# A change to a kernel

A Trainium2 kernel in raw Bass. Each change is traced through the code before it is run; then its result is given, and at the end why.

## The inputs

From the reference program:

~~~python
kernel_name = 'mk_seq_preln_d1_jaxref_r8_7ce3b1'
~~~

The reference program's inputs, by name, type and shape:

~~~text
L0_attn_x: float32 [4, 1024, 128]
L0_attn_Wqkv: float32 [128, 384]
L0_attn_Wout: float32 [128, 128]
L0_ffn_group_centroids: float32 [8, 128]
L0_ffn_expert_centroids: float32 [32, 128]
L0_ffn_bias: float32 [32]
L0_ffn_wg: float32 [32, 128, 256]
L0_ffn_wu: float32 [32, 128, 256]
L0_ffn_wd: float32 [32, 256, 128]
L0_ffn_sg: float32 [128, 256]
L0_ffn_su: float32 [128, 256]
L0_ffn_sd: float32 [256, 128]
~~~

## The kernel

This version passes the check below. Parts that the changes do not touch are left out, as marked.

~~~python
from collections import namedtuple
from contextlib import ExitStack
import concourse.bass as bass
from concourse import mybir
F32 = mybir.dt.float32
F32R = mybir.dt.float32r
BF16 = mybir.dt.bfloat16
U32 = mybir.dt.uint32
ALU = mybir.AluOpType
ACT = mybir.ActivationFunctionType
AX = mybir.AxisListType
P = 128
H, DH, WIN = 16, 8, 64
HALF = DH // 2
STRIP = 64
NS = P // STRIP
NG = H // NS
# ... lines 18 to 21 left out
PW = 2 * P
NX = 4
NU = PW // P * H // 4
NEG = -1e30
NE, NGR, TOPG, TOPK = 32, 8, 4, 4
EPG = NE // NGR
FF = 256
EPS = 1e-5
# ... lines 30 to 32 left out
def constants(N, T):
# ... lines 34 to 45 left out
    fields = {
# ... lines 47 to 54 left out
        "first": np.tile(np.arange(NE) * (cap // P), (P, 1)),
# ... lines 56 to 60 left out
    at, where = 0, {}
# ... lines 62 to 65 left out
def block_kernel(nc, x, w_qkv, w_out, group_c, expert_c, bias, w_g, w_u, w_d, s_g, s_u, s_d, const, out, where, cap):
    BT, T, D = x.shape
    N = BT * T
    NT = N // P
# ... lines 70 to 72 left out
    ROW = D + 2
    OOB = float(1 << 20)
    QK_SCALE = float(DH) ** -0.5
    CH = cap // 2
    TAB = where["cos"][0]
# ... lines 78 to 83 stand in the diff
    NFILL = 4
    assert all(n * ST >= PW * k for k, n in enumerate(FILL_ROWS[:3])) and cap <= 3 * PW
    assert D == P and cap % P == 0 and NT % 2 == 0 and H * DH == D and T % PW == 0 and T // PW == NX
    x_v = x.rearrange("b (t p) d -> p (b t) d", p=P)
    out_v = out.rearrange("b (t p) d -> p (b t) d", p=P)
    slots_d = nc.dram_tensor("expert_slots", [NSLOT, ROW], F32, kind="Internal").ap()
    pairs_d = nc.dram_tensor("pair_results", [N * TOPK, D], F32, kind="Internal").ap()
    q_d = nc.dram_tensor("rotated_queries", [NP, NPART, DH, NS, NG * PW], BF16, kind="Internal").ap()
    k_d = nc.dram_tensor("rotated_keys", [NP, NPART, DH, NS, NG * (WIN + PW)], BF16, kind="Internal").ap()
    slots_v = slots_d.rearrange("(e p j) c -> e p (j c)", p=P, j=ST)
    pairs_v = pairs_d.rearrange("(p t k) d -> t p (k d)", p=P, k=TOPK)
    with ExitStack() as ctx:
        def sb(name, shape, dt=F32, stack=None):
            return (stack or ctx).enter_context(nc.sbuf_tensor(name, shape, dt))
# ... lines 98 to 101 left out
        x_all = sb("x_all", [P, NT, D])
        xT_all = sb("xT_all", [P, WIN + N])
        xfT_all = xT_all[:, WIN:WIN + N]
        cst = sb("cst", [P, TAB])
        def field(name):
            at, n = where[name]
            return cst[:, at:at + n]
        ident = field("ident")
        numbers = field("numbers")
        pair = field("pair")
        wqkv = sb("wqkv", [P, 3 * D])
        wp = sb("wp", [P, 2, D])
        wsw = sb("wsw", [P, 2, D])
        wout = sb("wout", [P, D])
# ... lines 116 to 120 left out
        pick = sb("pick", [P, NG, P], BF16)
        mT = sb("mT", [P, PW], BF16)
        cent = sb("cent", [NGR + NE, D])
        cent_sq = sb("cent_sq", [NGR + NE, D])
# ... lines 125 to 140 stand in the diff
        rr = sb("rr", [P, 2, PW])
        r1 = sb("r1", [P, 2, PW])
        parts = sb("parts", [P, 2, 3, 2, WIN + PW], BF16)
        tabs = sb("tabs", [P, 2, T])
        mx = sb("mx", [P, 2, NS, NG])
        mp = sb("mp", [P, 2, NS, STRIP], BF16)
        pvT = sb("pvT", [P, 2, 512])
        rec = sb("rec", [P, 2, H])
        on = sb("on", [P, 2, D])
        oT = sb("oT", [P, PW])
        xfe = sb("xfe", [P, NB, 2, TOPK, ROW])
        sc = sb("sc", [P, 2, NGR + NE])
# ... lines 153 to 156 left out
        geq = sb("geq", [P, 2, NGR, TOPG])
        gsel = sb("gsel", [P, 2, NGR])
        gpen = sb("gpen", [P, 2, NGR])
# ... lines 160 to 170 left out
        sidx = sb("sidx", [P, NB, 2, TOPK], U32)
        sgw = sb("sgw", [P, FF])
        suw = sb("suw", [P, FF])
        sdw = sb("sdw", [P, 2, D])
        wgu = sb("wgu", [P, 2, 2, FF])
        wdn = sb("wdn", [P, 2, 2, D])
        fill = sb("fill", [P, ST, ROW])
        zero = sb("zero", [P, TOPK * D])
# ... lines 179 to 181 left out
        with ExitStack() as attention_only:
            qS = sb("qS", [P, NX, NG, PW], BF16, attention_only)
            kS = sb("kS", [P, NX, NG, WIN + PW], BF16, attention_only)
            pt = sb("pt", [P, NU, 512], F32, attention_only)
            vals = sb("vals", [P, 2, 2, 2, H, 32], F32, attention_only)
        wgu_parts = sb("wgu_parts", [P, 2, 2, 2, FF], F32R)
        xgT_parts = sb("xgT_parts", [P, 2, 2, cap], F32R)
        hact = sb("hact", [P, 2, 2, cap])
        sact = sb("sact", [P, 2, 2, 512])
# ... lines 191 to 201 stand in the diff
        S = namedtuple("Semaphores", names)(*[sem(n) for n in names])
        strips = [sem(f"strips{b}") for b in range(NX)]
        filled = [sem(f"filled{b}") for b in range(len(FILL_ROWS) - 1)]
        dispatched = [sem(f"dispatched{b}") for b in range(NB)]
# ... lines 206 to 210 left out
        def wait(eng, s, value):
            if not (isinstance(value, int) and value < 1):
                eng.wait_ge(s, value)
        def hold(eng):
            eng.nop(nofuse=True)
# ... lines 216 to 233 left out
                step(tile_of(m // 2, m % 2) if m < end else None,
                     tile_of((m - 1) // 2, (m - 1) % 2) if m > start else None)
        block = ctx.enter_context(nc.Block())
        @block.sync
# ... lines 238 to 247 stand in the diff
            def load_wdn(e, c):
                sp.dma_start(wdn[:, c], w_d[e].rearrange("(h p) n -> p h n", p=P)).then_inc(wdn_arrived[c], 16)
            def load_slots(e, c):
                sp.dma_start(xg[:, c].rearrange("p j c -> p (j c)"), slots_v[e]).then_inc(xg_arrived[c], 16)
            def zero_pairs():
                per = NT // NZERO
                for i in range(NZERO):
                    sp.dma_start(pairs_d.rearrange("(p t k) d -> p t (k d)", p=P, k=TOPK)[:, i * per:(i + 1) * per],
                                 zero[:, :].unsqueeze(1).broadcast_to([P, per, TOPK * D])).then_inc(S.zeroed, 16)
            def fill_slots(part, first, last):
                per = NE // NFILL
                lo, hi = FILL_ROWS[part:part + 2]
                for i in range(first, last):
                    sp.dma_start(slots_v[i * per:(i + 1) * per, lo:hi].rearrange("e p c -> p e c"),
                                 fill[lo:hi, :, :].rearrange("p j c -> p (j c)").unsqueeze(1)
                                 .broadcast_to([hi - lo, per, ST * ROW])).then_inc(filled[part], 16)
            def write_part(m, a):
                for w, (to, (first, step, count), lead) in enumerate(((q_d, Q_SLOTS[a], WIN), (k_d, K_SLOTS[a], 0))):
                    if w and a == 0:
                        sp.wait_ge(S.key_lead, m + 1)
                    rows = to[m, first:first + step * (count - 1) + 1:step].rearrange("n d s (g t) -> (d s g) n t", g=NG)
                    sp.dma_start(rows, parts[:, m % 2, a, w, lead:].unsqueeze(1)
                                 .broadcast_to([P, count, WIN + PW - lead])).then_inc(S.qk_written, 16)
            sp.wait_ge(S.fill_done, 3)
            fill_slots(0, 0, 2)
            sp.wait_ge(S.strip_fill, 2)
            for m in range(NP):
                sp.wait_ge(S.split_hi, m + 1)
                write_part(m, 0)
                sp.wait_ge(S.split_mid, m + 1)
                write_part(m, 1)
                sp.wait_ge(S.split_lo, m + 1)
# ... lines 280 to 285 stand in the diff
                                     given[m, :, :, s].rearrange("r d t -> (r d) t")).then_inc(strips[m % NX], 16)
                if m < 2:
                    fill_slots(0, 2 + m, 3 + m)
                elif m < 2 * len(FILL_ROWS) - 2:
                    fill_slots(m // 2, m % 2 * 2, m % 2 * 2 + 2)
                if m == NX:
                    sp.dma_start(sgw[:, :], s_g).then_inc(S.w_loaded, 16)
                    sp.dma_start(suw[:, :], s_u).then_inc(S.w_loaded, 16)
                    sp.dma_start(sdw[:, :, :], s_d.rearrange("(c p) n -> p c n", c=2)).then_inc(S.w_loaded, 16)
# ... lines 295 to 297 left out
            sp.wait_ge(S.zero_done, 1)
            zero_pairs()
            for b in range(NB):
                sp.wait_ge(dispatched[b], 16 * 2 * TOPK * len(range(b, NP, NB)))
            for e in range(2):
                load_slots(e, e)
            def reload(e, c):
                sp.wait_ge(S.xgT_done, 2 * (e - 1))
                sp.wait_ge(S.ypair_ready, e - 1)
                load_slots(e, c)
                sp.wait_ge(S.wgu_lo, e - 1)
                load_wgu(e, c)
            def reload_down(e, c):
                sp.wait_ge(S.down_done, e - 1)
# ... lines 312 to 320 left out
            for b in range(2):
                sp.wait_ge(y_sent[b], 16 * ST * (NE // 2))
            sp.wait_ge(S.zeroed, 16 * NZERO)
            pairs_in = pairs_d.rearrange("(p t k) d -> p t (k d)", p=P, k=TOPK)
            def load_results(q):
                c = q % (NR // 2)
                sp.dma_start(results[c].rearrange("p t k d -> p (t k d)"),
# ... lines 328 to 330 left out
            for q in range(NR // 2, NT // 2):
                sp.wait_ge(S.comb_step, CSTEPS * (q - NR // 2 + 1))
                load_results(q)
        @block.gpsimd
# ... lines 335 to 347 stand in the diff
                    g.indirect_dma_start(
                        out=slots_d, out_offset=bass.IndirectOffsetOnAxis(ap=sidx[:, m % NB, j, k:k + 1], axis=0),
                        in_=xfe[:, m % NB, j, k, :], in_offset=None, bounds_check=NSLOT - 1,
                        oob_is_err=False).then_inc(dispatched[m % NB], 16)
                def paced(maxima_done):
# ... lines 353 to 373 stand in the diff
                    if z is not None:
                        pool.wait_ge(S.pos_read, z + 1)
                        hold(pool)
                    dispatch(y, 1, 1)
                    paced(4)
                    dispatch(y, 1, 2)
                    if f is not None:
# ... lines 381 to 392 stand in the diff
                    hold(pool)
# ... lines 394 to 400 stand in the diff
                        pool.wait_ge(S.xn_ready, 2 * n + 2)
                        hold(pool)
                    dispatch(z, 0, 2)
                    paced(8)
                    dispatch(z, 0, 3)
                    if p is None:
# ... lines 407 to 415 stand in the diff
                pool.wait_ge(S.yidx_ready, e + 1)
                for j in range(ST):
                    if j == 3 and more:
                        pool.wait_ge(S.h_mul, 4 * e + 8)
                    pool.wait_ge(S.y_evac, ST * e + (j + 1))
                    hold(pool)
                    g.indirect_dma_start(
                        out=pairs_d, out_offset=bass.IndirectOffsetOnAxis(ap=yidx[:, c, j:j + 1], axis=0),
                        in_=yout[:, c, j, :], in_offset=None, bounds_check=N * TOPK - 1,
# ... lines 425 to 431 left out
        def _(act):
            a = nc.scalar
            act.dma_start(wqkv[:, :], w_qkv).then_inc(S.wqkv_loaded, 16)
            act.dma_start(cent[0:NGR, :], group_c).then_inc(S.cent_loaded, 16)
            act.dma_start(cent[NGR:NGR + NE, :], expert_c).then_inc(S.cent_loaded, 16)
            act.dma_start(wout[:, :], w_out).then_inc(S.attn_w_loaded, 16)
            act.dma_start(bias_b[:, :], bias.rearrange("(o e) -> o e", o=1).broadcast_to([P, NE]))\
               .then_inc(S.attn_w_loaded, 16)
            act.wait_ge(S.cent_loaded, 32)
            a.activation(cent_sq[:, :], cent[:, :], ACT.Square, accum_out=cent_n[:, 0:1]).then_inc(S.cent_sum, 1)
            act.wait_ge(S.const_loaded, 16)
            a.copy(vals[:, :, :, :, :, :].rearrange("p x j b h c -> p (x j b h c)"),
                   field("zero").broadcast_to([P, 2 * 2 * 2 * H * 32])).then_inc(S.vals_zero, 1)
            def step(n, f, p, s, w, r, z):
                def exponentials(j, c):
                    if s is not None:
                        wait(act, S.pv_done, 2 * (s - 1) + (j + 1))
                        for st in range(NS):
                            u = 4 * j + NS * c + st
                            act.wait_ge(S.p2_scores, NU * s + (u + 1))
                            a.activation(pt[:, u], bank[2 + st][:, :], ACT.Exp, scale=QK_SCALE).then_inc(S.exp_done, 1)
                def values_out(m, j):
                    if m is not None:
                        act.wait_ge(S.pv_done, 2 * m + (j + 1))
                        wait(act, S.pvT_done, 2 * m - 1 + j)
                        a.copy(pvT[:, j], bank[6][:, :]).then_inc(S.pv_evac, 1)
                def middle():
                    if f is not None:
                        act.wait_ge(S.split_rest, f + 1)
                        a.copy(parts[:, f % 2, 1, :, WIN:], r1[:, :, :]).then_inc(S.split_mid, 1)
                values_out(w, 1)
# ... lines 463 to 469 stand in the diff
                    for j in range(2):
                        a.activation(ex4[:, j], ed4[:, j], ACT.Exp, accum_out=exs[:, j:j + 1]).then_inc(S.gate_exp, 1)
                exponentials(0, 1)
                if w is not None:
                    act.wait_ge(S.oT_done, w + 1)
                    a.copy(oT[:, :], bank[7][:, 0:PW]).then_inc(S.oT_evac, 1)
                if f is not None:
                    lead = parts[:, f % 2, :, 1, 0:WIN]
                    wait(act, S.qk_written, 16 * 6 * (f - 1))
                    if f % NX:
                        act.wait_ge(S.split_lo, f)
                        a.copy(lead, parts[:, 1 - f % 2, :, 1, PW:]).then_inc(S.key_lead, 1)
                    else:
                        a.copy(lead, field("zero").unsqueeze(2).broadcast_to([P, 3, WIN])).then_inc(S.key_lead, 1)
                    act.wait_ge(S.rope_sum, f + 1)
                    wait(act, S.qk_written, 16 * 6 * (f - 1))
                    a.copy(parts[:, f % 2, 0, :, WIN:], rr[:, :, :]).then_inc(S.split_hi, 1)
# ... lines 487 to 496 stand in the diff
                values_out(s, 0)
                if r is not None:
                    act.wait_ge(S.xfT_done, r + 1)
                    a.copy(xfT_all[:, r * PW:(r + 1) * PW], bank[5][:, 0:PW]).then_inc(S.xfT_evac, 1)
                exponentials(1, 0)
                if p is not None:
                    act.wait_ge(S.v_done, p + 1)
                    if p == 0:
                        act.wait_ge(S.vals_zero, 1)
                        act.wait_ge(S.fills, 3)
                    wait(act, S.pv_done, 2 * (p - 1))
                    new = bank[4][:, 0:PW].rearrange("p (j h d) -> p j h d", j=2, h=H)
                    b = p % 2
                    a.copy(vals[:, b, :, 1, :, 0:DH], new).then_inc(S.v_evac, 1)
                    a.copy(vals[WIN:P, b, :, 0, :, 0:DH], new[0:WIN]).then_inc(S.v_evac, 1)
                    a.copy(vals[0:WIN, b, 1, 0, :, 0:DH], new[WIN:P, 0]).then_inc(S.v_evac, 1)
                    if p:
                        act.wait_ge(S.v_evac, 3 * p)
                        a.copy(vals[0:WIN, b, 0, 0, :, 0:DH], vals[WIN:P, 1 - b, 1, 1, :, 0:DH]).then_inc(S.v_prev, 1)
                if s is not None:
                    middle()
                if f == 1:
                    a.copy(pick[:, :, :], field("head_rows").unsqueeze(2).broadcast_to([P, NG, P])).then_inc(S.pick_cast, 1)
# ... lines 520 to 532 left out
            def expert_step(en, e, ed):
# ... lines 534 to 545 left out
                if ed is not None:
# ... lines 547 to 550 left out
                    for j in range(ST):
                        a.activation(yout[:, ed.b, j], bank[6 + j // 4][:, j % 4 * D:(j % 4 + 1) * D], ACT.Copy,
                                     scale=ypair[:, ed.b, j, 1:2]).then_inc(S.y_evac, 1)
# ... lines 554 to 562 left out
        def _(pe):
# ... lines 564 to 566 left out
            def step(n, f, p, s, w, r, z):
                def first_scores(j, c):
# ... lines 569 to 583 left out
                    for i in range(4):
                        for st in range(NS):
                            rows = slice(STRIP * st, STRIP * (st + 1))
                            for hb in range(2):
                                at = j * P + hb * WIN
                                last = mm(bank[st][hb * WIN:(hb + 1) * WIN, i * P:(i + 1) * P],
# ... lines 590 to 594 left out
                def second_scores(j, c):
# ... lines 596 to 613 left out
                    for i in range(4):
                        for hb in range(2):
                            for st in range(NS):
                                rows = slice(STRIP * st, STRIP * (st + 1))
                                at = j * P + hb * WIN
                                last = mm(bank[2 + st][:, i * P + hb * WIN:i * P + (hb + 1) * WIN],
# ... lines 620 to 624 left out
                def weighted_values(m, j, c):
# ... lines 626 to 629 left out
                    for i in range(0, 4, 2):
                        for hb in range(2):
                            for ii in (i, i + 1):
                                for st in range(NS):
# ... lines 634 to 636 left out
                                    last = mm(bank[6][32 * (h % 4):32 * (h % 4 + 1), to:to + WIN],
# ... lines 638 to 641 left out
                def norm_turned():
# ... lines 643 to 646 left out
                    for j in range(2):
                        last = nc.tensor.transpose(bank[5][:, j * P:(j + 1) * P], xn[:, j], ident)
                    last.then_inc(S.xnT_done, 1)
                def projection_swapped():
# ... lines 651 to 653 left out
                    for c in range(2):
                        last = mm(bank[5][:, c * PW:(c + 1) * PW], wsw[:, c], xT_all[:, WIN + f * PW:WIN + (f + 1) * PW],
                                  start=True, stop=True)
                    last.then_inc(S.proj_done, 1)
                def projection():
# ... lines 659 to 663 left out
                    for c in range(2):
                        last = mm(bank[4][:, c * PW:(c + 1) * PW], wp[:, c], xT_all[:, WIN + f * PW:WIN + (f + 1) * PW],
# ... lines 666 to 683 left out
                if w is not None:
# ... lines 685 to 687 left out
                    for j in range(2):
                        for q in range(4):
                            last = nc.tensor.transpose(bank[6 + j][:, q * P:(q + 1) * P], pvT[:, j, q * P:(q + 1) * P],
# ... lines 691 to 711 left out
                if w is not None:
                    pe.wait_ge(S.onorm, w + 1)
                    for j in range(2):
                        last = nc.tensor.transpose(bank[7][:, j * P:(j + 1) * P], on[:, j], ident)
# ... lines 716 to 723 left out
                if w is not None:
                    pe.wait_ge(S.oT_evac, w + 1)
                    for j in range(2):
                        last = mm(bank[7][:, PW + j * D:PW + (j + 1) * D], oT[:, j * P:(j + 1) * P], wout[:, :],
                                  start=True, stop=True)
                    last.then_inc(S.wout_done, 1)
                if r is not None:
# ... lines 731 to 735 left out
                    for j in range(2):
                        last = nc.tensor.transpose(bank[5][:, j * P:(j + 1) * P], xfe[:, r % NB, j, 0, 0:D], ident)
# ... lines 738 to 740 left out
                if p is not None:
# ... lines 742 to 746 left out
                    for j in range(2):
                        at = WIN + p * PW + j * P
                        last = mm(bank[4][:, j * D:(j + 1) * D], xT_all[:, at:at + P], wqkv[:, 2 * D:3 * D],
# ... lines 750 to 753 left out
                if r is not None:
                    pe.wait_ge(S.xfT_evac, r + 1)
                    for j in range(2):
                        at = PW + j * (NGR + NE)
                        last = mm(bank[5][:, at:at + NGR + NE], xfT_all[:, r * PW + j * P:r * PW + (j + 1) * P],
# ... lines 759 to 763 left out
                if p is not None:
# ... lines 765 to 767 left out
                    for j in range(2):
                        last = nc.tensor.transpose(bank[7][:, :].bitcast(BF16)[:, j * P:(j + 1) * P],
# ... lines 770 to 779 left out
            def shared_step(m, md):
# ... lines 781 to 789 left out
                if md is not None:
                    pe.wait_ge(S.sh_mul, 2 * md.n + 2)
                    wait(pe, S.sh_added, md.n - 1)
                    for j in range(4):
                        for h in range(2):
                            last = mm(bank[4 + md.b][:, j * D:(j + 1) * D], sact[:, md.b, h, j * P:(j + 1) * P],
# ... lines 796 to 799 left out
            def expert_step(en, e, ed):
                def gate_up(ch):
                    for h in range(2):
                        for w in range(2):
                            wait(pe, (S.h_act, S.h_mul)[w],
                                 4 * e.n + (2 * ch + h - 1) if not isinstance(e.n, int) or e.n else 2 * ch + h - 1)
                            for wp, xp in ((0, 0), (0, 1), (1, 0)):
                                last = mm(bank[2 + 2 * w + h][:, 0:CH],
# ... lines 808 to 824 left out
                if ed is not None:
# ... lines 826 to 828 left out
                    for j in range(ST):
                        for h in range(2):
                            last = mm(bank[6 + j // 4][:, j % 4 * D:(j % 4 + 1) * D],
                                      hact[:, ed.b, h, j * P:(j + 1) * P], wdn[:, ed.b, h, :],
                                      start=(h == 0), stop=(h == 1))
                    last.then_inc(S.down_done, 1)
# ... lines 835 to 837 left out
            pe.wait_ge(S.h_act, 4 * NE)
            pe.wait_ge(S.h_mul, 4 * NE)
            shared_steps(shared_step, SHARED_EARLY, N // 512)
        @block.vector
# ... lines 842 to 871 stand in the diff
                                    AX.X, ALU.max).then_inc(S.p1_reduced, NS)
                top = mx[:, :, :, :].rearrange("p j s g -> p (j s) g")
                minus_part = lambda part: mp[:, :, :, part * NG:(part + 1) * NG].rearrange("p j s g -> p (j s) g")
                def minus():
                    dve.wait_ge(S.p1_reduced, NU * (p + 1))
                    wait(dve, S.mT_done, p)
                    if p == 0:
                        dve.wait_ge(S.fills, 3)
                    v.tensor_scalar(minus_part(0), top, -1.0, None, ALU.mult).then_inc(S.negm, 1)
                    dve.wait_ge(S.negm, 2 * p + 1)
                    v.scalar_tensor_tensor(minus_part(1), top, -1.0, minus_part(0), ALU.mult,
                                           ALU.subtract).then_inc(S.negm, 1)
# ... lines 884 to 898 stand in the diff
                    v.tensor_tensor(r1[:, :, :], rr[:, :, :], parts[:, f % 2, 0, :, WIN:], ALU.subtract).then_inc(S.split_rest, 1)
                def low():
                    dve.wait_ge(S.split_mid, f + 1)
                    wait(dve, S.qk_written, 16 * 6 * (f - 1))
                    v.tensor_tensor(parts[:, f % 2, 2, :, WIN:], r1[:, :, :], parts[:, f % 2, 1, :, WIN:], ALU.subtract).then_inc(S.split_lo, 1)
                def normalise():
                    sums = bank_pairs[3][:, :, :].rearrange("p j (h d) -> p j h d", h=H)
                    dve.wait_ge(S.pvT_done, 2 * w + 2)
                    v.reciprocal(rec[:, :, :], sums[:, :, :, DH]).then_inc(S.recip, 1)
                    wait(dve, S.oT_done, w)
                    dve.wait_ge(S.recip, w + 1)
                    v.tensor_tensor(on[:, :, :].rearrange("p j (h d) -> p j h d", h=H), sums[:, :, :, 0:DH],
                                    rec[:, :, :].unsqueeze(3).broadcast_to([P, 2, H, DH]), ALU.mult).then_inc(S.onorm, 1)
                def add_attention():
                    dve.wait_ge(S.wout_done, w + 1)
                    xs = x_all[:, 2 * w:2 * w + 2, :]
                    v.tensor_tensor(xs, xs, bank[7][:, PW:2 * PW].rearrange("p (j d) -> p j d", j=2), ALU.add)\
                     .then_inc(S.x1_ready, 1)
                def second_stats():
                    dve.wait_ge(S.x1_ready, w + 1)
                    for j in range(2):
# ... lines 920 to 949 stand in the diff
                        dve.wait_ge(S.attn_w_loaded, 16 * 2)
                    v.tensor_tensor(es[:, :, :], sc[:, :, NGR:NGR + NE],
                                    bias_b[:, :].unsqueeze(1).broadcast_to([P, 2, NE]), ALU.add).then_inc(S.route, 1)
                def groups():
                    for j in range(2):
                        hold(dve)
                        v.max(gm8[:, j], sc[:, j, 0:NGR]).then_inc(S.route, 1)
                    for j in range(2):
                        dve.wait_ge(S.route, 16 * r + 2 + j)
                        hold(dve)
                        v.max_index(gi8[:, j], gm8[:, j], sc[:, j, 0:NGR]).then_inc(S.route, 1)
                    dve.wait_ge(S.route, 16 * r + 5)
                    v.tensor_tensor(geq[:, :, :, :],
                                    numbers[:, 0:NGR].unsqueeze(1).unsqueeze(3).broadcast_to([P, 2, NGR, TOPG]),
                                    gi8[:, :, 0:TOPG].unsqueeze(2).broadcast_to([P, 2, NGR, TOPG]), ALU.is_equal)\
                     .then_inc(S.route, 1)
                    dve.wait_ge(S.route, 16 * r + 6)
                    v.tensor_reduce(gsel[:, :, :], geq[:, :, :, :], AX.X, ALU.add).then_inc(S.route, 1)
                def masked():
                    dve.wait_ge(S.route, 16 * r + 7)
                    v.tensor_scalar(gpen[:, :, :], gsel[:, :, :], 1e9, -1e9, ALU.mult, ALU.add).then_inc(S.route, 1)
# ... lines 971 to 1006 left out
                def places():
# ... lines 1008 to 1012 left out
                    v.scalar_tensor_tensor(place[:, :, :], over[:, :, :], OOB, both, ALU.mult, ALU.add)\
                     .then_inc(S.pos_read, 1)
                def chosen():
                    dve.wait_ge(S.pos_read, z + 1)
                    v.tensor_tensor(ohp[:, :, :, :], oh[:, :, :, :],
                                    place[:, :, :].unsqueeze(2).broadcast_to([P, 2, TOPK, NE]), ALU.mult).then_inc(S.slots, 1)
                    dve.wait_ge(S.slots, 2 * z + 2)
                    wait(dve, dispatched[z % NB], 16 * 2 * TOPK * (z // NB))
                    with nc.allow_low_precision("one whole number and zeros"):
                        v.tensor_reduce(sidx[:, z % NB], ohp[:, :, :, :], AX.X, ALU.add).then_inc(S.slot_ready, 1)
                def gates():
                    dve.wait_ge(S.gate_exp, 2 * z + 2)
                    v.reciprocal(exr[:, :], exs[:, :]).then_inc(S.gate_done, 1)
                    dve.wait_ge(S.gate_done, 2 * z + 1)
                    v.tensor_tensor(xfe[:, z % NB, :, :, D + 1], ex4[:, :, :],
                                    exr[:, :].unsqueeze(2).broadcast_to([P, 2, TOPK]), ALU.mult).then_inc(S.gate_done, 1)
                def at(m, operation, *args):
# ... lines 1030 to 1039 stand in the diff
                at(z, places)
                at(z, chosen)
                at(w, normalise)
                at(p, maxima, 0, 1)
# ... lines 1044 to 1058 stand in the diff
                at(r, scores)
                at(r, groups)
                if s is not None:
                    at(f, low)
                at(r, masked)
# ... lines 1064 to 1083 stand in the diff
                                 v.tensor_copy(eye2_b[:, :], field("eye2")),
                                 v.tensor_copy(marks[:, 0, 0], field("first"))):
                        copy.then_inc(S.casts, 1)
                    dve.wait_ge(S.cent_len, 3)
# ... lines 1088 to 1093 stand in the diff
                    for h in range(2):
                        dve.wait_ge(S.sh_act, 2 * m.n + (h + 1))
                        dve.wait_ge(S.sh_gu, 4 * m.n + (2 * h + 2))
                        v.tensor_tensor(sact[:, m.b, h], sact[:, m.b, h], bank[2 + h][:, :], ALU.mult)\
                         .then_inc(S.sh_mul, 1)
                if md is not None:
                    dve.wait_ge(S.sh_down, md.n + 1)
                    xs = x_all[:, bass.ds(4 * md.n, 4), :]
                    v.tensor_tensor(xs, xs, bank[4 + md.b][:, :].rearrange("p (t d) -> p t d", d=D), ALU.add)\
                     .then_inc(S.sh_added, 1)
            shared_steps(shared_step, 0, SHARED_EARLY)
            def combine(q):
# ... lines 1106 to 1108 left out
                v.tensor_tensor(two[:, :, 0:2], two[:, :, 0:2], two[:, :, 2:TOPK], ALU.add).then_inc(S.half_sum, 1)
                xp = x_all[:, 2 * q:2 * q + 2, :]
                for k in range(2):
# ... lines 1112 to 1114 left out
                    v.tensor_tensor(xp, xp, two[:, :, k], ALU.add).then_inc(S.comb_step, 1)
# ... lines 1116 to 1183 left out
~~~

## The check

Each version is built for the chip and then run in the instruction-level simulator with its race detector on. The run must end, and the outputs must be finite and agree with the reference within bounds. A version can fail by a data race, a semaphore race, a deadlock, NaN or inf, wrong values, a read of memory that it has not written, or a refusal by the build. The simulator fills memory that was never written with NaN and refuses most reads of bytes that still belong to an earlier tile. The race detector takes semaphore waits and drains, with what follows from them, as order. Queue order serves between TensorE's matmuls and transposes, except in the row-tile case below; on another engine it does not order a compute instruction's write after an earlier compute instruction's read, whatever the distance. It also counts as data races, when nothing orders them, two engines on one PSUM bank and 32-partition quadrant, reads included; two matmuls from different row tiles of one tiling mode into one bank and quadrant; and two Pool instructions in which different Q7 cores both read or both write the same 16 partitions, the cores being counted from each operand's start partition. A wait on an engine's compute instruction covers its earlier compute instructions. Most reads of SBUF or PSUM bytes last written under another tensor's name are refused, padding included.

## Change 1, to the kernel above

~~~diff
--- before.py
+++ after.py
@@ -78,6 +78,9 @@
     SHARED_EARLY = 2
     NR = 16
     CSTEPS = 2
+    GROUPS = ((0, 2), (2, 4), (4, 12), (12, 20), (20, 28), (28, 32))
+    def group_of(n):
+        return [g for g, (first, last) in enumerate(GROUPS) if first <= 2 * n < last][0]
     NB = 3
     NZERO = 8
     FILL_ROWS = (0, 52, 103, P)
@@ -125,16 +128,19 @@
         cent_n = sb("cent_n", [NGR + NE, 4])
         centT = sb("centT", [P, NGR + NE])
         bias_b = sb("bias_b", [P, NE])
-        mhalf = sb("mhalf", [P, 4])
-        st1 = sb("st1", [P, 2, 6])
+        mhalf = sb("mhalf", [P, 8])
+        powers = sb("powers", [P, 3, 2])
+        st1 = sb("st1", [P, NT, 6])
         st2 = sb("st2", [P, 2, 6])
-        mv1 = sb("mv1", [P, 2, 2, 2])
+        mv1 = sb("mv1", [P, NT, 2])
         mv2 = sb("mv2", [P, 2, 2, 2])
-        ve1 = sb("ve1", [P, 2])
-        pn = sb("pn", [P, 2, 2])
-        pin = sb("pin", [P, 2, 2])
-        pout = sb("pout", [P, 2, 2, 2])
-        ve = sb("ve", [P, 2, 2])
+        ve1 = sb("ve1", [P, NT])
+        pn = sb("pn", [P, NT])
+        off1 = sb("off1", [P, NT])
+        pin = sb("pin", [P, 3, 2])
+        pout = sb("pout", [P, 2, 3, 2])
+        off2 = sb("off2", [P, 2])
+        unit = sb("unit", [P, 2])
         xn = sb("xn", [P, 2, D])
         ta = sb("ta", [P, 2, PW])
         tb = sb("tb", [P, 2, PW])
@@ -191,11 +197,11 @@
         yout = sb("yout", [P, 2, ST, D])
         rload = sb("rload", [P, NR, TOPK, D])
         results = [rload[:, 2 * c:2 * c + 2] for c in range(NR // 2)]
-        names = """const_loaded tab_loaded x_first x_loaded wqkv_loaded attn_w_loaded w_loaded cent_loaded fill_done zero_done
+        names = """const_loaded tab_loaded x_first x_next x_loaded wqkv_loaded attn_w_loaded w_loaded cent_loaded fill_done zero_done
         zeroed cent_sum cent_len cent_unit centT_done centT_evac casts pick_cast fills swapped strip_fill strip_pen key_lead
-        ln1 n_pow xn_ready xnT_done xnT_evac proj_done rope_c rope_s rope_sum split_hi split_rest split_mid split_lo
+        st1_done mv1_done ve1_ready n_pow off1_ready xn_ready xnT_done xnT_evac proj_done rope_c rope_s rope_sum split_hi split_rest split_mid split_lo
         qk_written v_done v_evac v_prev vals_zero p1_scores p1_reduced negm mT_done mT_evac
-        p2_scores exp_done pv_done pv_evac pvT_done recip onorm oT_done oT_evac wout_done x1_ready ln2 w_pow xf_ready xf_copied
+        p2_scores exp_done pv_done pv_evac pvT_done recip onorm oT_done oT_evac wout_done x1_ready ln2 powers_set w_pow off2_ready unit_ready xf_ready xf_copied
         xfT_done xfT_evac router_done sc_ready route gate_exp gate_done sel_ready acc_ready pos_done
         pos_read slots slot_ready sh_gu sh_act sh_mul sh_down sh_added
         xgT_done xgT_hi xgT_lo wgu_hi wgu_lo gu_done h_act h_mul down_done y_evac ypair_ready yidx_ready half_sum comb_step stored""".split()
@@ -238,10 +244,11 @@
         def _(sp):
             sp.dma_start(x_all[:, 0:4, :], x_v[:, 0:4, :]).then_inc(S.x_first, 16)
             sp.dma_start(cst[:, :], const[:, 0:TAB]).then_inc(S.const_loaded, 16)
+            sp.dma_start(x_all[:, 4:12, :], x_v[:, 4:12, :]).then_inc(S.x_next, 16)
             sp.dma_start(tabs[:, :, :], const[:, TAB:TAB + 2 * T].rearrange("p (w t) -> p w t", w=2))\
               .then_inc(S.tab_loaded, 16)
             sp.wait_ge(S.wqkv_loaded, 16)
-            sp.dma_start(x_all[:, 4:NT, :], x_v[:, 4:NT, :]).then_inc(S.x_loaded, 16)
+            sp.dma_start(x_all[:, 12:NT, :], x_v[:, 12:NT, :]).then_inc(S.x_loaded, 16)
             def load_wgu(e, c):
                 sp.dma_start(wgu[:, c, 0], w_g[e]).then_inc(wgu_arrived[c], 16)
                 sp.dma_start(wgu[:, c, 1], w_u[e]).then_inc(wgu_arrived[c], 16)
@@ -280,6 +287,8 @@
                 write_part(m, 2)
                 wait(sp, S.p2_scores, NU * (m - NX + 1))
                 sp.wait_ge(S.qk_written, 16 * 6 * (m + 1))
+                if m == 0:
+                    sp.wait_ge(S.strip_pen, 1)
                 for strip, given in ((qS, q_d), (kS, k_d)):
                     for s in range(NS):
                         sp.dma_start(strip[STRIP * s:STRIP * s + PEN_ROW, m % NX].rearrange("p g t -> p (g t)"),
@@ -335,13 +344,30 @@
         def _(pool):
             g = nc.gpsimd
             g.memset(mhalf[:, :], -0.5).then_inc(S.cent_len, 1)
+            g.memset(powers[:, 0], -0.5).then_inc(S.powers_set, 1)
+            g.memset(powers[:, 1], 0.5).then_inc(S.powers_set, 1)
+            g.memset(powers[:, 2], -0.5).then_inc(S.powers_set, 1)
             g.memset(fill[:, :, 0:D], 0.0).then_inc(S.fill_done, 1)
             g.memset(fill[:, :, D:D + 1], OOB).then_inc(S.fill_done, 1)
             g.memset(fill[:, :, D + 1:ROW], 0.0).then_inc(S.fill_done, 1)
             g.memset(qS[:, :, :, :].rearrange("p x g t -> p (x g t)").bitcast(F32), 1.0019378662109375).then_inc(S.strip_fill, 1)
+            def first_power(group):
+                first, last = GROUPS[group]
+                pool.wait_ge(S.ve1_ready, group + 1)
+                pool.wait_ge(S.cent_len, 1)
+                g.tensor_tensor(pn[:, first:last], ve1[:, first:last], mhalf[:, 0:last - first], ALU.pow).then_inc(S.n_pow, 1)
+            first_power(0)
+            first_power(1)
+            pool.wait_ge(S.cent_sum, 1)
+            g.tensor_scalar(cent_n[:, 1:2], cent_n[:, 0:1], 1e-24, None, ALU.max).then_inc(S.cent_len, 1)
+            pool.wait_ge(S.cent_len, 2)
+            g.tensor_tensor(cent_n[:, 2:3], cent_n[:, 1:2], mhalf[0:NGR + NE, 0:1], ALU.pow).then_inc(S.cent_len, 1)
+            g.memset(kS[:, :, :, :].rearrange("p x g t -> p (x g t)").bitcast(F32), 0.0).then_inc(S.strip_fill, 1)
             g.memset(zero[:, :], 0.0).then_inc(S.zero_done, 1)
             g.memset(xT_all[:, 0:WIN], 0.0).then_inc(S.fills, 1)
             g.memset(mp[:, :, :, :], 0.0).then_inc(S.fills, 1)
+            pool.wait_ge(S.vals_zero, 1)
+            g.memset(vals[:, :, :, :, :, DH:DH + 1], 1.0).then_inc(S.fills, 1)
             def step(n, f, p, s, w, r, z):
                 y = z - 1 if z is not None and 0 < z and z - 1 + 4 < NP else None
                 def dispatch(m, j, k):
@@ -353,21 +379,10 @@
                     if p is not None:
                         pool.wait_ge(S.p1_reduced, NU * p + maxima_done)
                         hold(pool)
-                def first_power():
-                    pool.wait_ge(S.ln1, 5 * n + 5)
-                    if n == 0:
-                        pool.wait_ge(S.cent_len, 1)
-                    g.tensor_tensor(pn[:, n % 2], ve1[:, :], mhalf[:, 0:2], ALU.pow).then_inc(S.n_pow, 1)
-                if n is not None and s is None:
-                    first_power()
-                if n == 0:
-                    pool.wait_ge(S.cent_sum, 1)
-                    g.tensor_scalar(cent_n[:, 1:2], cent_n[:, 0:1], 1e-24, None, ALU.max).then_inc(S.cent_len, 1)
-                    pool.wait_ge(S.cent_len, 2)
-                    g.tensor_tensor(cent_n[:, 2:3], cent_n[:, 1:2], mhalf[0:NGR + NE, 0:1], ALU.pow)\
-                     .then_inc(S.cent_len, 1)
-                    pool.wait_ge(S.vals_zero, 1)
-                    g.memset(vals[:, :, :, :, :, DH:DH + 1], 1.0).then_inc(S.fills, 1)
+                if f is not None and f < 3:
+                    first_power(f + 2)
+                if f == 2:
+                    first_power(5)
                 if y is not None:
                     paced(2)
                     dispatch(y, 1, 0)
@@ -381,12 +396,10 @@
                         pool.wait_ge(S.rope_sum, f + 1)
                         hold(pool)
                     dispatch(y, 1, 3)
-                if n is not None and s is not None:
-                    first_power()
                 if z is not None:
                     if z < len(FILL_ROWS) - 1:
                         pool.wait_ge(filled[z], 16 * NFILL)
-                    pool.wait_ge(S.xf_copied, 3 * z + 3)
+                    pool.wait_ge(S.xf_copied, z + 1)
                     pool.wait_ge(S.xf_ready, 2 * z + 2)
                     pool.wait_ge(S.gate_done, 2 * z + 2)
                     pool.wait_ge(S.slot_ready, z + 1)
@@ -394,7 +407,7 @@
                     paced(6)
                     dispatch(z, 0, 0)
                     if w is not None:
-                        pool.wait_ge(S.ln2, 8 * w + 4)
+                        pool.wait_ge(S.ln2, 6 * w + 4)
                         hold(pool)
                     dispatch(z, 0, 1)
                     if n is not None:
@@ -407,9 +420,12 @@
                         for k in range(TOPK):
                             dispatch(z, 1, k)
                 if w is not None:
-                    pool.wait_ge(S.ln2, 8 * w + 8)
-                    g.tensor_tensor(pout[:, w % 2], pin[:, :, :], mhalf[:, :].rearrange("p (a j) -> p a j", a=2), ALU.pow)\
-                     .then_inc(S.w_pow, 1)
+                    pool.wait_ge(S.ln2, 6 * w + 6)
+                    if w == 0:
+                        pool.wait_ge(S.powers_set, 3)
+                    wait(pool, S.xf_ready, 2 * (w - 1))
+                    wait(pool, S.unit_ready, w - 1)
+                    g.tensor_tensor(pout[:, w % 2], pin[:, :, :], powers[:, :, :], ALU.pow).then_inc(S.w_pow, 1)
             attention_steps(step)
             pool.wait_ge(S.zeroed, 16 * NZERO)
             def scatter(e, c, more):
@@ -463,7 +479,20 @@
                 if f is not None:
                     act.wait_ge(S.xnT_done, f + 1)
                     a.copy(xT_all[:, WIN + f * PW:WIN + (f + 1) * PW], bank[5][:, 0:PW]).then_inc(S.xnT_evac, 1)
+                if n is not None:
+                    act.wait_ge(S.off1_ready, group_of(n) + 1)
+                    wait(act, S.xnT_done, n)
+                    for t in (2 * n, 2 * n + 1):
+                        a.activation(xn[:, t % 2], x_all[:, t, :], ACT.Identity, bias=off1[:, t:t + 1], scale=pn[:, t:t + 1])\
+                         .then_inc(S.xn_ready, 1)
                 exponentials(0, 0)
+                if r is not None:
+                    act.wait_ge(S.off2_ready, r + 1)
+                    wait(act, dispatched[r % NB], 16 * 2 * TOPK * (r // NB))
+                    for j in range(2):
+                        a.activation(xfe[:, r % NB, j, :, 0:D], x_all[:, 2 * r + j:2 * r + j + 1, :].broadcast_to([P, TOPK, D]),
+                                     ACT.Identity, bias=off2[:, j:j + 1], scale=pout[:, r % 2, 0, j:j + 1])\
+                         .then_inc(S.xf_ready, 1)
                 if z is not None:
                     act.wait_ge(S.route, 16 * z + 15)
                     wait(act, S.gate_done, 2 * z)
@@ -487,10 +516,6 @@
                 if s is None:
                     middle()
                 if r is not None:
-                    act.wait_ge(S.xf_ready, 2 * r + 2)
-                    for j in range(2):
-                        a.copy(xfe[:, r % NB, j, 1:TOPK, 0:D],
-                               xfe[:, r % NB, j, 0:1, 0:D].broadcast_to([P, TOPK - 1, D])).then_inc(S.xf_copied, 1)
                     a.copy(xfe[:, r % NB, :, :, D:D + 1],
                            pair[:, 2 * TOPK * r:2 * TOPK * (r + 1)].rearrange("p (j k o) -> p j k o", j=2, o=1))\
                      .then_inc(S.xf_copied, 1)
@@ -842,30 +867,41 @@
         def _(dve):
             v = nc.vector
             v.memset(ones_b[:, :], 1.0).then_inc(S.casts, 1)
-            v.memset(kS[:, :, :, :].rearrange("p x g t -> p (x g t)").bitcast(F32), 0.0).then_inc(S.strip_fill, 1)
+            dve.wait_ge(S.wqkv_loaded, 16)
+            for w in range(2):
+                given = wqkv[:, w * D:(w + 1) * D].rearrange("p (g s c i) -> p c i s g", s=NS, c=2, i=HALF)
+                into = wsw[:, w].rearrange("p (c i s g) -> p c i s g", c=2, i=HALF, s=NS)
+                for c in range(2):
+                    v.tensor_copy(into[:, c], given[:, 1 - c]).then_inc(S.swapped, 1)
+                v.tensor_copy(wp[:, w].rearrange("p (d s g) -> p d s g", s=NS, g=NG),
+                              wqkv[:, w * D:(w + 1) * D].rearrange("p (g s d) -> p d s g", s=NS, d=DH))\
+                 .then_inc(S.swapped, 1)
+            def statistics(first, last):
+                for t in range(first, last):
+                    v.bn_stats(st1[:, t], x_all[:, t, :]).then_inc(S.st1_done, 1)
+                for t in range(first, last):
+                    dve.wait_ge(S.st1_done, t + 1)
+                    hold(dve)
+                    v.bn_aggr(mv1[:, t], st1[:, t]).then_inc(S.mv1_done, 1)
+            def variances(group):
+                first, last = GROUPS[group]
+                dve.wait_ge(S.mv1_done, last)
+                v.tensor_scalar(ve1[:, first:last], mv1[:, first:last, 1], EPS, None, ALU.add).then_inc(S.ve1_ready, 1)
+            def offsets(group):
+                first, last = GROUPS[group]
+                dve.wait_ge(S.n_pow, group + 1)
+                v.scalar_tensor_tensor(off1[:, first:last], mv1[:, first:last, 0], -1.0, pn[:, first:last], ALU.mult, ALU.mult)\
+                 .then_inc(S.off1_ready, 1)
             dve.wait_ge(S.x_first, 16)
+            for g in range(2):
+                statistics(*GROUPS[g])
+                variances(g)
+            for g in range(2):
+                offsets(g)
             def step(n, f, p, s, w, r, z):
                 row = lambda t: x_all[:, t, :]
                 by_group = lambda ap: ap.rearrange("p j (g e) -> p j g e", g=NGR)
                 by_head = lambda bk: bk[:, :].rearrange("p (h d) -> p h d", h=H)
-                def first_stats():
-                    if n == 2:
-                        dve.wait_ge(S.x_loaded, 16)
-                    for j in range(2):
-                        v.bn_stats(st1[:, j], row(2 * n + j)).then_inc(S.ln1, 1)
-                    for j in range(2):
-                        dve.wait_ge(S.ln1, 5 * n + 1 + j)
-                        hold(dve)
-                        v.bn_aggr(mv1[:, n % 2, j], st1[:, j]).then_inc(S.ln1, 1)
-                    dve.wait_ge(S.ln1, 5 * n + 4)
-                    wait(dve, S.n_pow, n)
-                    v.tensor_scalar(ve1[:, :], mv1[:, n % 2, :, 1], EPS, None, ALU.add).then_inc(S.ln1, 1)
-                def first_norm():
-                    dve.wait_ge(S.n_pow, n + 1)
-                    wait(dve, S.xnT_done, n)
-                    for j in range(2):
-                        v.tensor_scalar(xn[:, j], row(2 * n + j), mv1[:, n % 2, j, 0:1], pn[:, n % 2, j:j + 1],
-                                        ALU.subtract, ALU.mult).then_inc(S.xn_ready, 1)
                 def maxima(j, c):
                     dve.wait_ge(S.p1_scores, NU * p + 4 * j + NS * (c + 1))
                     v.tensor_reduce(mx[:, j, :, 4 * c:4 * c + 4], bank_pairs[0][:, :, :].rearrange("p s (c j) -> p s c j", c=4),
@@ -884,15 +920,30 @@
                 def rotate():
                     at = f % NX * PW
                     if f == 0:
+                        dve.wait_ge(S.x_next, 16)
+                    if f == 1:
+                        dve.wait_ge(S.x_loaded, 16)
+                    group = GROUPS[f + 2] if f < 3 else None
+                    if group:
+                        statistics(group[0], group[0] + 5)
+                    if f == 0:
                         dve.wait_ge(S.tab_loaded, 16)
                     for q, (t, bk, done) in ((1, (tb, bank[5], S.rope_s)), (0, (ta, bank[4], S.rope_c))):
                         dve.wait_ge(S.proj_done, 2 * f + 2 - q)
                         v.tensor_tensor(t[:, :, :], bk[:, :].rearrange("p (c t) -> p c t", c=2),
                                         tabs[:, q:q + 1, at:at + PW].broadcast_to([P, 2, PW]), ALU.mult).then_inc(done, 1)
+                        if group and q:
+                            statistics(group[0] + 5, group[0] + 7)
                     dve.wait_ge(S.rope_c, f + 1)
                     dve.wait_ge(S.rope_s, f + 1)
                     wait(dve, S.split_hi, f)
                     v.tensor_tensor(rr[:, :, :], ta[:, :, :], tb[:, :, :], ALU.add).then_inc(S.rope_sum, 1)
+                    if group:
+                        statistics(group[0] + 7, group[1])
+                        variances(f + 2)
+                    if f == 2:
+                        statistics(*GROUPS[5])
+                        variances(5)
                 def rest():
                     dve.wait_ge(S.split_hi, f + 1)
                     wait(dve, S.split_mid, f)
@@ -920,30 +971,26 @@
                         hold(dve)
                         v.bn_stats(st2[:, j], row(2 * w + j)).then_inc(S.ln2, 1)
                     for j in range(2):
-                        dve.wait_ge(S.ln2, 8 * w + 1 + j)
+                        dve.wait_ge(S.ln2, 6 * w + 1 + j)
                         hold(dve)
                         v.bn_aggr(mv2[:, w % 2, j], st2[:, j]).then_inc(S.ln2, 1)
                 def lengths():
                     var = mv2[:, w % 2, :, 1]
-                    dve.wait_ge(S.ln2, 8 * w + 4)
+                    dve.wait_ge(S.ln2, 6 * w + 4)
                     wait(dve, S.w_pow, w)
-                    v.tensor_scalar(pin[:, 0], var, EPS, None, ALU.add).then_inc(S.ln2, 1)
-                    dve.wait_ge(S.ln2, 8 * w + 5)
-                    v.reciprocal(ve[:, 0], pin[:, 0]).then_inc(S.ln2, 1)
-                    dve.wait_ge(S.ln2, 8 * w + 6)
-                    v.scalar_tensor_tensor(ve[:, 1], ve[:, 0], float(D), var, ALU.mult, ALU.mult).then_inc(S.ln2, 1)
-                    dve.wait_ge(S.ln2, 8 * w + 7)
-                    v.tensor_scalar(pin[:, 1], ve[:, 1], 1e-24, None, ALU.max).then_inc(S.ln2, 1)
+                    v.tensor_scalar(pin[:, 0:2], var.unsqueeze(1).broadcast_to([P, 2, 2]), EPS, None, ALU.add).then_inc(S.ln2, 1)
+                    v.tensor_scalar(pin[:, 2], var, float(D), 1e-24 * EPS, ALU.mult, ALU.max).then_inc(S.ln2, 1)
                 def second_norm():
                     dve.wait_ge(S.w_pow, r + 1)
-                    wait(dve, dispatched[r % NB], 16 * 2 * TOPK * (r // NB))
-                    for j in range(2):
-                        v.tensor_scalar(xfe[:, r % NB, j, 0, 0:D], row(2 * r + j), mv2[:, r % 2, j, 0:1],
-                                        pout[:, r % 2, 0, j:j + 1], ALU.subtract, ALU.mult).then_inc(S.xf_ready, 1)
+                    wait(dve, S.xf_ready, 2 * r)
+                    v.scalar_tensor_tensor(off2[:, :], mv2[:, r % 2, :, 0], -1.0, pout[:, r % 2, 0], ALU.mult, ALU.mult)\
+                     .then_inc(S.off2_ready, 1)
+                    v.tensor_tensor(unit[:, :], pout[:, r % 2, 1], pout[:, r % 2, 2], ALU.mult).then_inc(S.unit_ready, 1)
                 def scores():
                     dve.wait_ge(S.router_done, r + 1)
+                    dve.wait_ge(S.unit_ready, r + 1)
                     v.tensor_tensor(sc[:, :, :], bank[5][:, PW:PW + 2 * (NGR + NE)].rearrange("p (j e) -> p j e", j=2),
-                                    pout[:, r % 2, 1].unsqueeze(2).broadcast_to([P, 2, NGR + NE]), ALU.mult)\
+                                    unit[:, :].unsqueeze(2).broadcast_to([P, 2, NGR + NE]), ALU.mult)\
                      .then_inc(S.sc_ready, 1)
                     dve.wait_ge(S.sc_ready, r + 1)
                     if r == 0:
@@ -1030,10 +1077,12 @@
                     if m is not None:
                         operation(*args)
                 if s is None:
-                    at(n, first_stats)
                     at(f, rotate)
                     at(f, rest)
-                    at(n, first_norm)
+                    if f is not None:
+                        offsets(f + 2)
+                    if f == 2:
+                        offsets(5)
                     at(f, low)
                 at(p, maxima, 0, 0)
                 at(r, second_norm)
@@ -1044,15 +1093,11 @@
                 if s is not None:
                     at(f, rotate)
                 at(z, gates)
-                if s is not None:
-                    at(n, first_stats)
                 at(p, maxima, 1, 0)
                 if s is not None:
                     at(f, rest)
                 at(w, add_attention)
                 at(w, second_stats)
-                if s is not None:
-                    at(n, first_norm)
                 at(p, maxima, 1, 1)
                 at(p, minus)
                 at(w, lengths)
@@ -1064,20 +1109,8 @@
                 at(r, experts)
                 at(r, mark)
                 at(r, totals)
-                if n == 0:
-                    dve.wait_ge(S.wqkv_loaded, 16)
-                    for w in range(2):
-                        given = wqkv[:, w * D:(w + 1) * D].rearrange("p (g s c i) -> p c i s g", s=NS, c=2, i=HALF)
-                        into = wsw[:, w].rearrange("p (c i s g) -> p c i s g", c=2, i=HALF, s=NS)
-                        for c in range(2):
-                            v.tensor_copy(into[:, c], given[:, 1 - c]).then_inc(S.swapped, 1)
-                        v.tensor_copy(wp[:, w].rearrange("p (d s g) -> p d s g", s=NS, g=NG),
-                                      wqkv[:, w * D:(w + 1) * D].rearrange("p (g s d) -> p d s g", s=NS, d=DH))\
-                         .then_inc(S.swapped, 1)
+                if f == 0:
                     dve.wait_ge(S.const_loaded, 16)
-                    dve.wait_ge(S.strip_fill, 1)
-                    v.tensor_copy(kS[:, 0, :, 0:WIN], field("pen").unsqueeze(2).broadcast_to([P, NG, WIN])).then_inc(S.strip_pen, 1)
-                if f == 0:
                     for copy in (v.tensor_copy(ident_b[:, :], ident),
                                  v.tensor_copy(before_b[:, :], field("before")),
                                  v.tensor_copy(maskq_b[:, :], field("maskq")),
@@ -1088,6 +1121,8 @@
                     v.tensor_scalar(cent_sq[:, :], cent[:, :], cent_n[:, 2:3], None, ALU.mult).then_inc(S.cent_unit, 1)
                     dve.wait_ge(S.centT_done, 1)
                     v.tensor_copy(centT[:, :], bank[0][:, 0:NGR + NE]).then_inc(S.centT_evac, 1)
+                    dve.wait_ge(S.strip_fill, 2)
+                    v.tensor_copy(kS[:, 0, :, 0:WIN], field("pen").unsqueeze(2).broadcast_to([P, NG, WIN])).then_inc(S.strip_pen, 1)
             attention_steps(step)
             def shared_step(m, md):
                 if m is not None:
~~~

### Trace

**Step 1. The hunks in order.**
- GROUPS and `group_of`: tiles 0-2, 2-4, 4-12, 12-20, 20-28, 28-32.
- Buffers: `mhalf` grows to 8 columns. `powers`, `off1`, `off2` and `unit` are new. `st1`, `mv1`, `ve1` and `pn` become per tile. `pin` and `pout` get three rows. `ve` goes.
- Semaphores: `ln1` goes. `x_next`, `st1_done`, `mv1_done`, `ve1_ready`, `off1_ready`, `powers_set`, `off2_ready` and `unit_ready` come.
- SP: x loads in three pieces; m=0 waits on `strip_pen`.
- Pool: the `vals` ones and the `cent_n` work move ahead of the loop, and the `kS` memset comes there from DVE. `first_power` goes per group. The `pout` power has three rows.
- ACT: writes `xn` and all TOPK copies in `xfe`. `xf_copied` is now one per r.
- DVE: weight swaps move first; statistics by group; `offsets`, `off2`, `unit`; `ln2` is six per w; the pen copy moves to f==0.

**Step 2. Are group indices and counts right?** `rload` with NR=16 and a GROUPS end of 32 fit NT=32, NP=16. The preamble does tiles 0-3, so `st1_done`=4, `mv1_done`=4, `ve1_ready`=2. At f=0 the calls are `statistics(4, 9)`, `(9, 11)`, `(11, 12)`, in tile order, so the wait `t + 1` is exact and `variances(2)` waits `mv1_done` 12. f=1 covers 12..19. f=2 covers 20..27, then 28..31, and `variances(5)` raises `ve1_ready` to 6. Pool calls `first_power(f + 2)` for f=0,1,2 and `first_power(5)` at f=2, in the same order. The widest group has 8 tiles, which is `mhalf`'s width.

**Step 3. Is every offset really issued?** `offsets(f + 2)` stands only under `if s is None`. If s were already 0 at f=2, `off1_ready` would stop at 4 and n=10 would hang. `attention_steps` is partly left out. The code gives a hint: `y` is dropped when `z - 1 + 4 < NP` fails, which makes p = z+4 and s = p-1. SP allows NX=4 strip buffers and waits for `p2_scores` of m-4, which fits s = f-3. With that lag s is None exactly for f=0,1,2, so groups 2 to 5 are all issued. A lag of four would index `offsets(5)` early and twice, so three is the only one that fits the printed code. This is an inference from the printed lines.

**Step 4. When does ACT need them?** n=2 (tiles 4,5) waits `off1_ready` 3. With f = n-1 that step has f=1, and `offsets(2)` was issued in the step of f=0. There DVE's `rest` waits `split_hi` 1, which ACT reaches after `xn` of n=1 (group 1, done in the preamble). n=6 needs group 3, issued at f=1; n=10 and n=14 need groups 4 and 5, issued at f=2. No cycle appears.

**Step 5. Does the preamble deadlock?** DVE waits `wqkv_loaded`, swaps, then waits `x_first`, raises `ve1_ready` to 2 and waits `n_pow` 1. Pool's earlier memsets wait on nothing, and `first_power(0)` needs `ve1_ready` 1 and `cent_len` 1, where the first increment is the `mhalf` memset. Pool then waits `cent_sum` and `vals_zero`, which ACT raises before its loop from DMAs alone. SP's `strip_fill` 2 comes after both powers, which need only `x_first` and `wqkv_loaded`, both issued without it. The preamble drains.

**Step 6. The kS fill, pen and DMA.** Pool writes `kS` (second `strip_fill`), DVE waits `strip_fill` 2 and writes the pen, and SP waits `strip_pen` 1 before its first strip DMA. DVE gets there at the end of f==0 after `cent_len` 3 and `centT_done`; the printed DVE waits before it do not need strips. The order memset, pen, DMA is closed by `if m == 0: sp.wait_ge(S.strip_pen, 1)`.

**Step 7. x tiles.** Statistics of 4..11 follow `x_next`; those of 12 and up follow `x_loaded` at f=1. ACT reads a tile of x only after its group's `off1_ready`, which follows the load of that group's tiles. `add_attention` later overwrites tiles 2w and 2w+1. The DVE reads in `bn_stats` are covered by the `st1_done` waits, and ACT's read reaches DVE through `xn`, the transposes and `wout_done`. ACT's read for `xfe` is held before the shared add by `router_done`, since PE reads `xfe`.

**Step 8. The second norm's buffers.** `ln2` gives 2 `bn_stats`, 2 `bn_aggr` and 2 `lengths` writes, six per w; the waits read 6w+4 and 6w+6. `pin` is reused after `w_pow` w. `pout[:, w % 2]` last served w-2; Pool waits `xf_ready` 2(w-1) for ACT's scale and `unit_ready` w-1 for DVE, whose `off2` read is earlier on DVE. `off2` is rewritten after `xf_ready` 2r. `unit` is rewritten after `scores` waited `sc_ready` for the previous r. `mv2` is reread only before `unit_ready`, which `scores` waits on. `powers` is covered by `powers_set` 3.

**Step 9. xfe and the dispatch.** ACT waits `dispatched[r % NB]` at 128·(r//3) itself. For r=3, all eight DMAs of z=0 were issued by the step of z=1, one step earlier. DVE's `gates` writes column D+1 after `chosen` waited the same count. Dispatch waits `xf_ready` 2z+2 and `xf_copied` z+1, matching one copy per r.

**Step 10. Legality and numbers.** Identity takes a `[P, 1]` bias and scale, which the Trainium skill's page "ScalarE: Activation LUTs" allows as per-partition pointers for func(scale·in + bias). x·pn − mean·pn equals the old form to rounding. `unit` = (var+eps)^0.5·(D·var)^-0.5, which is the old length factor. Pool operands all start at partition 0, so the Q7 split agrees. Space grows by about 1.3 KiB per partition; the total cannot be formed.

**Step 11. What did the removed DVE norm order?** `xn_ready` used to come from DVE after `rotate` had read bank 5. It now comes from ACT early in the step. PE's `norm_turned` writes bank 5, so it needs its own wait on `rope_s` or a later DVE event. Its waits (lines 643-646) are left out. Separate `rope_s` and `rope_c` semaphores for banks 5 and 4 are compatible with explicit PE waits, but this place stays open.

**Step 12. Weighing.** No printed line gives a fault. The riskiest new access is ACT's rewrite of `xfe` with `pout` as scale, closed by the `dispatched` wait on ACT and `wait(pool, S.xf_ready, 2 * (w - 1))`. What remains is bank 5 in the unseen PE waits (a data race) and the lag of step 3 (a hang). The forecast is a pass.

Verdict before the run: it passes the check (chance of passing: 69 in 100).

### Result

The version passed the check.

## Why change 1 passed

A near version failed with a data race:

~~~text
RaceCondition: Single-core race (core 0)
WRITE(kS) without proper synchronization with prior op WRITE(kS) which is DVE instruction #50, but this WRITE is only synchronized with DVE instructions through #42. The current op is SDMA packets on HWDGE queue of SP (qSPDynamicHW) engines 0,1,2,3,4,5,6,7,8,9,10,11,12,13,14,15 (#14 on engine 0).
Prior Instruction I-8323 : DVE TensorCopy wait:S[strip_fill]>=2 out=[dt.bfloat16@kS_set:[[10240, 128], [320, 8], [1, 64]]] in=[dt.float32@cst_set+521:[[746, 128], [0, 8], [0, 64]]]  update:S[strip_pen]++1
[cut]
~~~

From that version to this one:

~~~diff
--- before.py
+++ after.py
@@ -288,4 +288,6 @@
                 wait(sp, S.p2_scores, NU * (m - NX + 1))
                 sp.wait_ge(S.qk_written, 16 * 6 * (m + 1))
+                if m == 0:
+                    sp.wait_ge(S.strip_pen, 1)
                 for strip, given in ((qS, q_d), (kS, k_d)):
                     for s in range(NS):
~~~

The easiest place to break was the order of three writes to `kS`: the zero fill, the pen copy and SP's strip DMA. This change moves the fill to Pool and puts the pen copy at the end of DVE's block for `f == 0`, behind `dve.wait_ge(S.strip_fill, 2)`. Nothing else that SP waits on before its strip DMAs of m=0 follows that copy: the splits of m=0 and `qk_written` can complete while DVE is still short of it. `if m == 0: sp.wait_ge(S.strip_pen, 1)` makes SP's first strip DMAs follow the copy, and through its `strip_fill` wait they follow the Pool fill too.

The near version lacks exactly these two lines. Its message names the pair: the DVE TensorCopy that updates `strip_pen`, DVE instruction #50, and an SDMA write of `kS` from SP's queue, synchronized with DVE only through #42. The copy writes `kS[:, 0, :, 0:WIN]`, and the DMA for m=0 fills `m % NX` = 0, so the bytes overlap on the strip rows. The deciding rule, that a DMA's write must be ordered after another engine's earlier write to the same bytes by semaphore waits or drains, with what follows from them, comes from the check's description; the message shows this pair without it.

In the kernel before the change, the pen copy stood under `if n == 0`, before the step of f=0, so its place in DVE's program protected the DMA through later DVE increments such as `rope_sum`.

On a chip. No chip run of this version is shown, and a pass in the simulator leaves that open.

The trace in hindsight. The forecast was right. Step 6 decided it: it names the pen and strip-DMA order and quotes the very line that the near version lacks. No step's conclusion is found false. One detail of step 3 is off: by the printed lines a lag of four would issue `offsets(5)` a second time, at f=3, but not early.

Recounted: groups end at tile 32; `st1_done` is 4 and `ve1_ready` is 2 after the preamble; `ln2` rises by six per w; the dispatch count at r=3 is 16·2·4 = 128.

Step 3 rested on an inferred lag of three, and step 11 on PE waits that are left out; the pass shows that neither place fails in the simulator. Step 12 ranked the rewrite of `xfe` as the riskiest access, while the near failure shows `kS` as the place that broke.

To carry over. When an initialising write moves later in its engine's program, check whether each DMA that overwrites the same bytes still waits, directly or through other engines, on a semaphore raised by that write or by a compute instruction or drain after it in that engine's program.
